# A change to a kernel

A Trainium2 kernel in raw Bass. Each change is traced through the code before it is run; then its result is given, and at the end why.

## The inputs

The reference program's inputs, by name, type and shape:

~~~text
x: float32 [4096, 512]
adj: int32 [4096, 4096]
L0_gnn_W: float32 [8, 512, 64]
L0_gnn_a1: float32 [8, 64]
L0_gnn_a2: float32 [8, 64]
L1_gnn_W: float32 [512, 512]
L1_gnn_a: float32 [1, 8, 128]
L2_gnn_W: float32 [512, 512]
L2_gnn_a_l: float32 [4, 128]
L2_gnn_a_r: float32 [4, 128]
L3_gnn_w_self: float32 [512, 512]
L3_gnn_w_neigh: float32 [512, 512]
~~~

## The kernel

This version passes the check below. Parts that the changes do not touch are left out, as marked.

~~~python
import concourse.bass as bass
from concourse import mybir
from contextlib import ExitStack
F32 = mybir.dt.float32
BF16 = mybir.dt.bfloat16
F16 = mybir.dt.float16
I32 = mybir.dt.int32
ALU = mybir.AluOpType
ACT = mybir.ActivationFunctionType
AX = mybir.AxisListType
N = 4096
F = 512
P = 128
NC = N // P
KC = F // P
EPS = 1e-5
SLOPE = 0.2
VSCALE = 512.0
ONE = 1
# ... lines 20 to 29 left out
        self.H = heads
        self.D = F // heads
# ... lines 32 to 38 left out
def load_adjacency(nc, adj, mask, mask_dram, ident_bf):
    ctx = ExitStack()
    with ctx:
        raw = [ctx.enter_context(nc.sbuf_tensor(f"adj_raw{b}", [P, N], I32)) for b in range(2)]
        one = [ctx.enter_context(nc.sbuf_tensor(f"adj_one{b}", [P, N], BF16)) for b in range(2)]
        G = 4
        odd = [ctx.enter_context(nc.sbuf_tensor(f"adj_odd{b}", [P, NC // 2, G * P], BF16)) for b in range(2)]
        turned = [[ctx.enter_context(nc.psum_tensor(f"adj_turned{b}{g}", [P, 8, P], BF16)) for g in range(4)]
                  for b in range(2)]
        sems = []
        def sem(name):
            sems.append(nc.alloc_semaphore(name))
            return sems[-1]
# ... lines 52 to 61 left out
        def _(sp):
            with sp.Fori(0, NC // 2) as t:
                for b in range(2):
                    sp.wait_ge(converted[b], ONE + t)
                    sp.dma_start(raw[b][:, :], adj[bass.ds((2 * t + b) * P, P), :]).then_inc(loaded[b], 16)
        @block.vector
        def _(dve):
            with dve.Fori(0, NC // 2) as t:
                for b in range(2):
# ... lines 71 to 74 left out
                    for g in range(2):
                        dve.wait_ge(bank_turned[b], ONE + 4 * t + g + 1)
                        nc.vector.tensor_copy(mask[:, 8 * g:8 * g + 8, bass.ds((2 * t + b) * P, P)],
                                              turned[b][g][:, :, :]).then_inc(kept[b], 1)
        @block.scalar
        def _(act):
            with act.Fori(0, NC // (2 * G)) as t:
                for s in range(2):
                    act.wait_ge(stored[s], ONE + 16 * t)
                    for c in range(G):
                        b = c % 2
                        for g in range(2, 4):
                            act.wait_ge(bank_turned[b], ONE + 4 * (4 * t + 2 * s + c // 2) + g + 1)
                            nc.scalar.activation(odd[s][:, 8 * (g - 2):8 * (g - 2) + 8, c * P:(c + 1) * P],
                                                 turned[b][g][:, :, :], ACT.Copy).then_inc(staged[b], 1)
# ... lines 90 to 92 left out
            for s in range(2):
                act.wait_ge(stored[s], ONE + 16 * (NC // (2 * G)))
        @block.tensor
        def _(pe):
            with pe.Fori(0, NC // 2) as t:
                for b in range(2):
# ... lines 99 to 101 left out
                    for g in range(4):
                        for c in range(8):
                            j = (2 * (8 * (g % 2) + c) + g // 2) * P
                            last = nc.tensor.transpose(turned[b][g][:, c, :], one[b][:, j:j + P], ident_bf[:, :])
                        last.then_inc(bank_turned[b], 1)
    free_semaphores(nc, sems)
class Norm:
    def __init__(self, nc, sb, sem, G):
        self.nc, self.G = nc, G
# ... lines 111 to 118 left out
        self.step = sem("norm_step")
        self.STEPS = G + 10
        self.ve_ready, self.ln_done, self.rs0_ready = sem("ve_ready"), sem("ln_done"), sem("rs0_ready")
        self.ready = sem("x_ready")
    def rows(self, dve, g, x, b):
        nc, G, step, base = self.nc, self.G, self.step, ONE + self.STEPS * g
        st, mt = self.stats, self.mt
        for c in range(G):
            nc.vector.bn_stats(st[:, c, :], x[:, b, c, :]).then_inc(step, 1)
        dve.wait_ge(self.ready, ONE + G * g)
        dve.wait_ge(step, base + G)
        nc.vector.tensor_tensor(mt[:, 0, :], st[:, :, 1], st[:, :, 4], ALU.subtract).then_inc(step, 1)
        nc.vector.tensor_tensor(mt[:, 1, :], st[:, :, 1], st[:, :, 4], ALU.add).then_inc(step, 1)
        nc.vector.tensor_tensor(mt[:, 2, :], st[:, :, 2], st[:, :, 5], ALU.add).then_inc(step, 1)
        dve.wait_ge(step, base + G + 3)
        nc.vector.tensor_tensor(mt[:, 3, :], mt[:, 0, :], mt[:, 0, :], ALU.mult).then_inc(step, 1)
        nc.vector.tensor_scalar(mt[:, 4, :], mt[:, 2, :], 1.0 / F, EPS, ALU.mult, ALU.add).then_inc(step, 1)
        nc.vector.tensor_scalar(self.mean[:, :], mt[:, 1, :], 0.5, None, ALU.mult).then_inc(step, 1)
        dve.wait_ge(step, base + G + 6)
        nc.vector.scalar_tensor_tensor(self.ve[:, :], mt[:, 3, :], 0.25, mt[:, 4, :], ALU.mult, ALU.add).then_inc(self.ve_ready, 1)
        dve.wait_ge(self.rs0_ready, ONE + g + 1)
        nc.vector.tensor_tensor(self.rt[:, 0, :], self.rs0[:, :], self.rs0[:, :], ALU.mult).then_inc(step, 1)
        dve.wait_ge(step, base + G + 6 + 1)
        nc.vector.tensor_tensor(self.rt[:, 1, :], self.rt[:, 0, :], self.ve[:, :], ALU.mult).then_inc(step, 1)
        dve.wait_ge(step, base + G + 6 + 2)
        nc.vector.tensor_scalar(self.rt[:, 2, :], self.rt[:, 1, :], -0.5, 1.5, ALU.mult, ALU.add).then_inc(step, 1)
        dve.wait_ge(step, base + G + 6 + 3)
        nc.vector.tensor_tensor(self.rs[:, :], self.rt[:, 2, :], self.rs0[:, :], ALU.mult).then_inc(step, 1)
        dve.wait_ge(step, base + G + 6 + 4)
        for c in range(G):
            nc.vector.tensor_scalar(x[:, b, c, :], x[:, b, c, :], self.mean[:, c:c + 1], self.rs[:, c:c + 1],
                                    ALU.subtract, ALU.mult).then_inc(self.ready, 1)
    def rsqrt(self, act, g):
        act.wait_ge(self.ve_ready, ONE + g + 1)
        self.nc.scalar.activation(self.lnv[:, :], self.ve[:, :], ACT.Ln).then_inc(self.ln_done, 1)
        act.wait_ge(self.ln_done, ONE + g + 1)
        self.nc.scalar.activation(self.rs0[:, :], self.lnv[:, :], ACT.Exp, scale=-0.5).then_inc(self.rs0_ready, 1)
def add_elu(nc, dve, g, xg, og, neg, sems):
    dve.wait_ge(sems["added"], ONE + 2 * g)
    nc.vector.tensor_scalar(neg[:, :, :], og, 0.0, None, ALU.min).then_inc(sems["neg"], 1)
    nc.vector.scalar_tensor_tensor(xg, og, 0.0, xg, ALU.max, ALU.add).then_inc(sems["added"], 1)
    dve.wait_ge(sems["exp"], ONE + g + 1)
    dve.wait_ge(sems["added"], ONE + 2 * g + 1)
    nc.vector.scalar_tensor_tensor(xg, neg[:, :, :], -1.0, xg, ALU.add, ALU.add).then_inc(sems["added"], 1)
def prepare(nc, lay, number, x_in, attn, elu, w, a_src, a_dst, x_out, v_dram, f1_dram, cols, ident):
    H, D = lay.H, lay.D
    f12, beta, ndelta, rowf = cols
    G = 4
    NG = NC // G
    ln = attn is not None
    LOADS = 16 * (2 if ln else 1)
    ctx = ExitStack()
    with ctx:
        def sb(name, shape, dt):
            return ctx.enter_context(nc.sbuf_tensor(f"{name}_{number}", shape, dt))
        def ps(name, shape, dt):
            return ctx.enter_context(nc.psum_tensor(f"{name}_{number}", shape, dt))
        sems = []
        def sem(name):
            sems.append(nc.alloc_semaphore(f"{name}_{number}"))
# ... lines 179 to 185 stand in the diff
            o = sb("o", [P, 2, G, F], F32)
            neg = wa_tmp
# ... lines 188 to 218 stand in the diff
        block = ctx.enter_context(nc.Block())
# ... lines 220 to 229 stand in the diff
                    .then_inc(w_loaded, 16)
# ... lines 231 to 244 stand in the diff
            dve.wait_ge(a_loaded, ONE + 32)
            for k in range(2):
                nc.vector.tensor_tensor(wa_tmp[:, :, :], w_sb[:, :, :],
                                        a_bc[:, k:k + 1, :].to_broadcast([P, KC, F]), ALU.mult).then_inc(wa_step, 1)
                dve.wait_ge(wa_step, ONE + 2 * k + 1)
                nc.vector.tensor_reduce(wa[:, :, k * H:(k + 1) * H],
# ... lines 251 to 257 stand in the diff
                    add_elu(nc, dve, g, xg, og, neg, eluw)
                else:
# ... lines 260 to 267 stand in the diff
                nc.vector.tensor_copy(beta[:, bass.ds(G * g, G), :, 0:H], ebr[:, :, :, :]).then_inc(rho_step, 1)
                dve.wait_ge(rho_step, ONE + 4 * g + 3)
# ... lines 270 to 309 stand in the diff
            dve.wait_ge(rf_step, ONE + 4)
# ... lines 311 to 386 stand in the diff
                    elif c == 0:
                        pe.wait_ge(x_loaded[b], ONE + LOADS * r + LOADS)
                    if c < 2:
                        pe.wait_ge(xT_ready, ONE + G * g)
                    else:
                        pe.wait_ge(xT_ready, ONE + G * g + c - 1)
# ... lines 393 to 420 stand in the diff
    f12, beta, ndelta, rowf = cols
    D1 = D + 1
    NB = CB // CPB
    BLOCKS = H * NIB
    U = 4
    ROUNDS = NC // U
    ctx = ExitStack()
    with ctx:
        def sb(name, shape, dt):
            return ctx.enter_context(nc.sbuf_tensor(f"{name}_{number}", shape, dt))
        sems = []
        def sem(name):
            sems.append(nc.alloc_semaphore(f"{name}_{number}"))
            return sems[-1]
        val = sb("val", [P, NC, VW], F16)
        f1b = [sb(f"f1b{b}", [P, 1, IB], F32) for b in range(2)]
        odd = [sb(f"odd{k}", [P, IB], BF16) for k in range(U // 2)]
        y = [sb(f"y{u}", [P, IB], BF16) for u in range(U)]
        S = [sb(f"S{b}", [P, IB], BF16) for b in range(2)]
        T = [sb(f"T{b}", [P, IB], BF16) for b in range(2)]
        part = sb("part", [P, 2, NB, CPB, D1], F32)
        res = part[:, 1, :, :, :].rearrange("p n q d -> p (n q d)")[:, 0:CB * D]
        rden = sb("rden", [P, NB, CPB], F32)
        acc = ctx.enter_context(nc.psum_tensor(f"acc_{number}", [P, NB, 512], F32))
# ... lines 445 to 455 left out
        v_v = v_dram[:, 0:H * VW].rearrange("(q c p) m -> q p c m", c=U, p=P)
        out_v = attn.rearrange("(b c p) f -> b p c f", c=CB, p=P)
        @block.sync
        def _(sp):
            def f1_load(h, ib, b):
                sp.dma_start(f1b[b][:, :, :], f1_dram[bass.ds(h, 1), ib * IB:(ib + 1) * IB].partition_broadcast(P))\
                    .then_inc(f1_loaded[b], 16)
            def v_load(h, q):
                sp.dma_start(val[:, bass.ds(q * U, U), :], v_v[q][:, :, bass.ds(h * VW, VW)])\
                    .then_inc(v_last_loaded if isinstance(q, int) and q == ROUNDS - 1 else v_loaded, 16)
            def odd_loads(m, ib, jq):
                for k in range(U // 2):
                    sp.wait_ge(z_ready[2 * k + 1], ONE + m * ROUNDS + jq)
                    sp.dma_start(odd[k][:, :], mask_dram[2 * jq + k][:, ib * IB:(ib + 1) * IB])\
                        .then_inc(odd_loaded[k], 16)
            def next_values(h, m, q):
                for u in range(U):
                    sp.wait_ge(st_used[u], ONE + m * ROUNDS + q + 1)
                v_load(h + 1, q)
            def store(h, ib, m):
                sp.wait_ge(res_ready, ONE + m + 1)
                sp.dma_start(out_v[ib][:, :, bass.ds(h * D, D)], res.rearrange("p (c d) -> p c d", c=CB)).then_inc(res_stored, 16)
            def head(h, first, last):
                for ib in range(NIB):
                    m = h * NIB + ib
                    odd_loads(m, ib, 1)
                    if not (first and ib == 0):
                        if ib == 0:
                            next_values(h - 1, m - 1, ROUNDS - 1)
                            store(h - 1, NIB - 1, m - 1)
                        else:
                            store(h, ib - 1, m - 1)
                        if not (last and ib == NIB - 1):
                            for u in range(U):
                                sp.wait_ge(y_ready[u], ONE + ROUNDS * m)
# ... lines 491 to 494 left out
                    with sp.Fori(2, ROUNDS) as jq:
                        odd_loads(m, ib, jq)
                        if ib == NIB - 1 and not last:
                            next_values(h, m, jq - 2)
                    if not (last and ib == NIB - 1):
# ... lines 500 to 508 left out
            with sp.Fori(1, H - 1) as h:
                head(h, False, False)
            head(H - 1, False, True)
            store(H - 1, NIB - 1, BLOCKS - 1)
            sp.wait_ge(res_stored, ONE + 16 * BLOCKS)
        @block.scalar
        def _(act):
            AHEAD = 2
            def sign(m, s, jq, u):
# ... lines 518 to 520 left out
                nc.scalar.activation(y[u][:, :], f1b[s][:, 0, :], ACT.Sign, bias=f12[:, U * jq + u, bass.ds(H + h, 1)])\
                    .then_inc(y_ready[u], 1)
            def t_part(m, jq):
# ... lines 524 to 526 left out
                nc.scalar.activation(T[u % 2][:, :], y[u][:, :], ACT.Relu, scale=ndelta[:, U * jq + u, bass.ds(h, 1)])\
                    .then_inc(t_ready[u], 1)
            def rounds(m, s, last):
# ... lines 530 to 614 left out
        def _(pe):
            def sums(m, jq):
                R = m * ROUNDS + jq
                for u in range(U):
                    for k, (M, ready) in enumerate(((S, s_ready), (T, t_ready))):
                        pe.wait_ge(ready[u], ONE + R + 1)
                        for c in range(CB):
                            at = (2 * (c % CPB) + k) * D1
                            for part_of in range(2):
                                v0 = (2 * k + part_of) * D1
                                last = nc.tensor.matmul(acc[:, c // CPB, at:at + D1], M[u % 2][:, c * P:(c + 1) * P],
# ... lines 626 to 639 left out
def last_layer(nc, x_in, attn, w_self, w_neigh, mask, mask_dram, y_dram, x_dram, out, ident, ident_bf):
    number = 3
    G = 4
    NG = NC // G
    ctx = ExitStack()
    with ctx:
        def sb(name, shape, dt):
            return ctx.enter_context(nc.sbuf_tensor(f"{name}_{number}", shape, dt))
# ... lines 648 to 653 left out
def self_product(nc, G, NG, x_in, attn, w_self, w_neigh, y_dram, x_dram, ident, r_bc, x0):
    ctx = ExitStack()
    with ctx:
        def sb(name, shape, dt):
            return ctx.enter_context(nc.sbuf_tensor(f"{name}_3a", shape, dt))
        def ps(name, shape, dt):
            return ctx.enter_context(nc.psum_tensor(f"{name}_3a", shape, dt))
        sems = []
        def sem(name):
            sems.append(nc.alloc_semaphore(f"{name}_3a"))
            return sems[-1]
# ... lines 665 to 670 left out
        neg = sb("neg", [P, G, F], F32)
        xT = sb("xT", [P, 2, KC, P], F32)
        ys = sb("ys", [P, 2, F], F32)
        norm = Norm(nc, sb, sem, G)
        eluw = {k: sem(f"elu_{k}") for k in ("neg", "exp", "added")}
        pT = [ps(f"pT{b}", [P, KC, P], F32) for b in range(2)]
        pW = [ps(f"pW{b}", [P, F], F32) for b in range(2)]
        w_loaded, rn_ready, rnb_ready, r_done, r_copied = (sem(n) for n in ("w_loaded", "rn_ready", "rnb_ready", "r_done", "r_copied"))
        w_turned, wT_ready = sem("w_turned"), sem("wT_ready")
        x_loaded = [sem(f"x_loaded{b}") for b in range(2)]
        x_stored = [sem(f"x_stored{b}") for b in range(2)]
        x0_ready = sem("x0_ready")
        turned = [sem(f"turned{b}") for b in range(2)]
        xT_ready, y_done, y_copied = sem("xT_ready"), sem("y_done"), sem("y_copied")
# ... lines 685 to 687 left out
        x_v = x_in.rearrange("(g c p) f -> g p c f", c=G, p=P)
        o_v = attn.rearrange("(g c p) f -> g p c f", c=G, p=P)
        xo_v = x_dram.rearrange("(g c p) f -> g p c f", c=G, p=P)
# ... lines 691 to 718 left out
        def _(act):
# ... lines 720 to 723 left out
            def products(g, r, b):
                act.wait_ge(x0_ready, ONE + g + 1)
                act.dma_start(xo_v[g], x[:, b, :, :]).then_inc(x_stored[b], 16)
                for c in range(G):
                    act.wait_ge(turned[b], ONE + G * r + c + 1)
                    act.wait_ge(y_done, ONE + G * g + c - 1 if c else ONE + G * g)
                    nc.scalar.activation(xT[:, c % 2, :, :], pT[c % 2][:, :, :], ACT.Copy).then_inc(xT_ready, 1)
                    act.wait_ge(y_done, ONE + G * g + c + 1)
                    act.wait_ge(y_stored[c % 2], ONE + 16 * (2 * g + c // 2))
                    nc.scalar.activation(ys[:, c % 2, :], pW[c % 2][:, :], ACT.Copy).then_inc(y_copied, 1)
                    act.wait_ge(y_copied, ONE + G * g + c + 1)
                    act.dma_start(y_v[G * g + c], ys[:, c % 2, :]).then_inc(y_stored[c % 2], 16)
# ... lines 736 to 753 left out
        def _(pe):
            pe.wait_ge(w_loaded, ONE + 32)
            for c in range(KC):
                if c >= 2:
                    pe.wait_ge(wT_ready, ONE + c - 1)
                for k in range(KC):
                    last = nc.tensor.transpose(pT[c % 2][:, k, :], w_rows[:, 0, k, c * P:(c + 1) * P], ident[:, :])
                last.then_inc(w_turned, 1)
            pe.wait_ge(rnb_ready, ONE + 1)
            for c in range(KC):
                last = nc.tensor.matmul(pW[0][:, c * P:(c + 1) * P], rn_b[:, c, :], ident[:, :], start=True, stop=True)
# ... lines 765 to 767 left out
            with pe.Fori(0, NG // 2) as r:
                for b in range(2):
                    g = 2 * r + b
                    for c in range(G):
# ... lines 772 to 776 left out
                        for kc in range(KC):
                            last = nc.tensor.transpose(pT[c % 2][:, kc, :], x[:, b, c, kc * P:(kc + 1) * P], ident[:, :])
# ... lines 779 to 784 left out
                        for kc in range(KC):
                            last = nc.tensor.matmul(pW[c % 2][:, :], xT[:, c % 2, kc, :], wT[:, kc, :],
# ... lines 787 to 789 left out
def neighbour_sums(nc, mask, mask_dram, ident_bf, x0, s_col):
    ctx = ExitStack()
    with ctx:
        def sb(name, shape, dt):
            return ctx.enter_context(nc.sbuf_tensor(f"{name}_3b", shape, dt))
        sems = []
        def sem(name):
            sems.append(nc.alloc_semaphore(f"{name}_3b"))
            return sems[-1]
# ... lines 799 to 801 left out
        acc = ctx.enter_context(nc.psum_tensor("acc_3b", [P, NC, 16], F32))
# ... lines 803 to 814 left out
        def _(dve):
# ... lines 816 to 821 left out
            nc.vector.tensor_tensor(rest[:, 1, :], rest[:, 0, :], parts[:, :, 1], ALU.subtract).then_inc(split, 1)
            dve.wait_ge(split, ONE + 4)
            nc.vector.tensor_copy(parts[:, :, 2], rest[:, 1, :]).then_inc(split, 1)
            for b in range(2):
                dve.wait_ge(used[b], ONE + NC // 4)
            nc.vector.tensor_reduce(s_col[:, :], acc[:, :, 0:3], AX.X, ALU.add).then_inc(summed, 1)
        @block.tensor
        def _(pe):
            def chunk(stationary, j):
                for c in range(NC):
                    last = nc.tensor.matmul(acc[:, c, 0:3], stationary[:, c * P:(c + 1) * P], parts[:, j, :],
                                            start=False, stop=False, skip_group_check=True)
                return last
            nc.tensor.matmul(acc[:, NC - 1, 14:16], ident_bf[:, :], ident_bf[:, 0:2], start=True, stop=True, skip_group_check=True)
            pe.wait_ge(split, ONE + 5)
            with pe.Fori(0, NC // 4) as t:
# ... lines 838 to 842 left out
def combine(nc, G, NG, y_dram, x_dram, r_bc, s_col, out):
    ctx = ExitStack()
    with ctx:
        def sb(name, shape, dt):
            return ctx.enter_context(nc.sbuf_tensor(f"{name}_3c", shape, dt))
        sems = []
        def sem(name):
            sems.append(nc.alloc_semaphore(f"{name}_3c"))
            return sems[-1]
        x = sb("x", [P, 2, G, F], F32)
        y = sb("y", [P, 2, G, F], F32)
        norm = Norm(nc, sb, sem, G)
# ... lines 855 to 859 left out
        x_v = x_dram.rearrange("(g c p) f -> g p c f", c=G, p=P)
# ... lines 861 to 863 left out
        def _(sp):
            with sp.Fori(0, NG // 2) as r:
                for b in range(2):
                    sp.wait_ge(stored[b], ONE + 16 * r)
                    sp.dma_start(x[:, b, :, :], x_v[2 * r + b]).then_inc(loaded[b], 16)
                    sp.dma_start(y[:, b, :, :], y_v[2 * r + b]).then_inc(loaded[b], 16)
        @block.scalar
        def _(act):
            with act.Fori(0, NG // 2) as r:
                for b in range(2):
                    g = 2 * r + b
                    norm.rsqrt(act, g)
                    act.wait_ge(norm.ready, ONE + G * g + G)
                    act.dma_start(out_v[g], x[:, b, :, :]).then_inc(stored[b], 16)
            for b in range(2):
                act.wait_ge(stored[b], ONE + 16 * (NG // 2))
        @block.vector
        def _(dve):
            with dve.Fori(0, NG // 2) as r:
                for b in range(2):
                    g = 2 * r + b
                    dve.wait_ge(loaded[b], ONE + 32 * r + 32)
                    for c in range(G):
                        nc.vector.scalar_tensor_tensor(y[:, b, c, :], r_bc[:, :], s_col[:, bass.ds(G * g + c, 1)],
                                                       y[:, b, c, :], ALU.mult, ALU.add).then_inc(y_step, 1)
# ... lines 889 to 892 left out
                    norm.rows(dve, g, x, b)
    free_semaphores(nc, sems)
def gat_kernel(nc, x, adj, W0, a1, a2, W1, a, W2, a_l, a_r, w_self, w_neigh, out):
    def dram(name, shape, dt):
        return nc.dram_tensor(name, shape, dt, kind="Internal").ap()
    f1_dram = dram("f1_rows", (8, N), F32)
    v_dram = dram("values", (N, 8 * 4 * 65), F16)
    attn = dram("attended", (N, F), F32)
    mask_dram = dram("mask_odd", (NC // 2, P, N), BF16)
    y_dram = dram("self_products", (N, F), F32)
    rows = [dram(f"rows{k}", (N, F), F32) for k in range(2)]
    ctx = ExitStack()
    with ctx:
        def sb(name, shape, dt):
            return ctx.enter_context(nc.sbuf_tensor(name, shape, dt))
        mask = sb("mask", [P, NC // 2, N], BF16)
        f12 = sb("f12", [P, NC, 16], F32)
        beta = sb("beta", [P, NC, 2, 8], BF16)
        rowf = sb("rowf", [P, NC, 16], F32)
        ndelta = sb("ndelta", [P, NC, 8], F32)
        ident = sb("ident", [P, P], F32)
        ident_bf = sb("ident_bf", [P, P], BF16)
        cols = (f12, beta, ndelta, rowf)
        made = ctx.enter_context(nc.semaphore("ident_made"))
        with nc.Block() as block:
            @block.gpsimd
            def _(pool):
                nc.gpsimd.memset(ident[:, :], 0.0).then_inc(made, 1)
                nc.gpsimd.memset(ident_bf[:, :], 0.0).then_inc(made, 1)
                pool.wait_ge(made, 2)
                for m in (ident, ident_bf):
                    nc.gpsimd.affine_select(out=m[:, :], in_=m[:, :], compare_op=ALU.not_equal, fill=1.0, base=0,
                                            pattern=[[-1, P]], channel_multiplier=1).then_inc(made, 1)
                pool.wait_ge(made, 4)
        eight, four = Layer(8), Layer(4)
        load_adjacency(nc, adj, mask, mask_dram, ident_bf)
        w0 = [W0[:, k * P:(k + 1) * P, :].rearrange("h k o -> k h o") for k in range(KC)]
        w1 = [W1[k * P:(k + 1) * P, :] for k in range(KC)]
        w2 = [W2[k * P:(k + 1) * P, :] for k in range(KC)]
        flat = [a1.rearrange("h o -> (h o)"), a2.rearrange("h o -> (h o)")]
        prepare(nc, eight, 0, x, None, False, w0, *flat, None, v_dram, f1_dram, cols, ident)
        attend(nc, eight, 0, mask, mask_dram, v_dram, f1_dram, attn, cols, ident_bf)
        flat = [a[0, :, k * 64:(k + 1) * 64] for k in range(2)]
        prepare(nc, eight, 1, x, attn, False, w1, *flat, rows[0], v_dram, f1_dram, cols, ident)
        attend(nc, eight, 1, mask, mask_dram, v_dram, f1_dram, attn, cols, ident_bf)
        flat = [m.rearrange("h o -> (h o)") for m in (a_l, a_r)]
        prepare(nc, four, 2, rows[0], attn, True, w2, *flat, rows[1], v_dram, f1_dram, cols, ident)
        attend(nc, four, 2, mask, mask_dram, v_dram, f1_dram, attn, cols, ident_bf)
        last_layer(nc, rows[1], attn, w_self, w_neigh, mask, mask_dram, y_dram, rows[0], out, ident, ident_bf)
_INS = ['x', 'adj', 'L0_gnn_W', 'L0_gnn_a1', 'L0_gnn_a2', 'L1_gnn_W', 'L1_gnn_a', 'L2_gnn_W', 'L2_gnn_a_l', 'L2_gnn_a_r',
        'L3_gnn_w_self', 'L3_gnn_w_neigh']
def kernel(**inputs):
    import numpy as np
# ... lines 946 to 952 stand in the diff
        arrays[f"in_{name}"] = a
        args.append(nc.dram_tensor(f"in_{name}", a.shape, mybir.dt.from_np(a.dtype), kind="ExternalInput").ap())
    args.append(nc.dram_tensor("out_0", (N, F), F32, kind="ExternalOutput").ap())
    gat_kernel(nc, *args)
    r = run_bass_kernel_spmd(nc, [arrays], core_ids=[0])
    return r.results[0]["out_0"]
~~~

## The check

Each version is built for the chip and then run in the instruction-level simulator with its race detector on. The run must end, and the outputs must be finite and agree with the reference within bounds. A version can fail by a data race, a semaphore race, a deadlock, NaN or inf, wrong values, a read of memory that it has not written, or a refusal by the build. The simulator fills memory that was never written with NaN and refuses most reads of bytes that still belong to an earlier tile. The race detector takes semaphore waits and drains, with what follows from them, as order. Queue order serves between TensorE's matmuls and transposes, except in the row-tile case below; on another engine it does not order a compute instruction's write after an earlier compute instruction's read, whatever the distance. It also counts as data races, when nothing orders them, two engines on one PSUM bank and 32-partition quadrant, reads included; two matmuls from different row tiles of one tiling mode into one bank and quadrant; and two Pool instructions in which different Q7 cores both read or both write the same 16 partitions, the cores being counted from each operand's start partition. A wait on an engine's compute instruction covers its earlier compute instructions. Most reads of SBUF or PSUM bytes last written under another tensor's name are refused, padding included.

## Change 1, to the kernel above

~~~diff
--- before.py
+++ after.py
@@ -179,7 +179,6 @@
             return sems[-1]
         w_sb = sb("w_sb", [P, KC, F], F32)
         wa_tmp = sb("wa_tmp", [P, KC, F], F32)
-        a_bc = sb("a_bc", [P, 2, F], F32)
         wa = sb("wa", [P, KC, 2 * H], F32)
         x = sb("x", [P, 2, G, F], F32)
         if ln:
@@ -188,31 +187,34 @@
             norm = Norm(nc, sb, sem, G)
             eluw = {k: sem(f"elu_{k}") for k in ("neg", "exp", "added")}
             x_ready = norm.ready
-        xT = sb("xT", [P, G, KC, P], F32)
-        fst = sb("fst", [P, G, 2 * H], F32)
-        fT = sb("fT", [2 * H, G, P], I32)
+        xT = sb("xT", [P, 2, G, KC, P], F32)
+        frows = sb("frows", [2 * H, G * P], F32)
+        f1out = sb("f1out", [2 * H, G * P], I32)
         ebd = sb("ebd", [P, G, 2, H], F32)
         ebr = sb("ebr", [P, G, 2, H], BF16)
         rec = sb("rec", [P, G, 2, H], F32)
         rho = sb("rho", [P, G, 2, H], F32)
         vf = [sb(f"vf{b}", [P, H, 2, D + 1], F32) for b in range(2)]
         vh = [sb(f"vh{b}", [P, H, 2, 2, D + 1], F16) for b in range(2)]
-        rfm = sb("rfm", [P, NC, H, 2], F32)
+        spare = [t[:, :, :, :].rearrange("p h k d -> p (h k d)") for t in vf]
+        a_bc = spare[0][:, 0:2 * F].rearrange("p (k f) -> p k f", k=2)
+        rfm = spare[1][:, 0:NC * H * 2].rearrange("p (c h k) -> p c h k", c=NC, h=H)
         pT = [ps(f"pT{b}", [P, KC, P], F32) for b in range(2)]
         pW = [ps(f"pW{c}", [P, F], F32) for c in range(G)]
-        pF = ps("pF", [P, G, P], F32)[:, :, 0:2 * H]
-        pFT_f = ps("pFT", [P, G, P], F32)[0:2 * H, :, :]
-        pFT = pFT_f.bitcast(I32)
+        pR = ps("pR", [P, G * P], F32)[0:2 * H, :]
+        pC = ps("pC", [P, G, P], F32)[:, :, 0:2 * H]
         w_loaded, a_loaded = sem("w_loaded"), sem("a_loaded")
-        wa_step, wa_ready = sem("wa_step"), sem("wa_ready")
+        wa_step = sem("wa_step")
         x_loaded = [sem(f"x_loaded{b}") for b in range(2)]
         x_stored = [sem(f"x_stored{b}") for b in range(2)]
         turned = [sem(f"turned{b}") for b in range(2)]
         xT_ready = sem("xT_ready")
-        f_done, f_copied = sem("f_done"), sem("f_copied")
-        fT_done, fT_copied, fT_stored = sem("fT_done"), sem("fT_copied"), sem("fT_stored")
-        wx_done, rho_step, v_ready = sem("wx_done"), sem("rho_step"), sem("v_ready")
-        high_ready, low_ready = sem("high_ready"), sem("low_ready")
+        pR_done, frows_ready, f1_ready, f1_stored = sem("pR_done"), sem("frows_ready"), sem("f1_ready"), sem("f1_stored")
+        pC_done, cols_ready, rho_step = sem("pC_done"), sem("cols_ready"), sem("rho_step")
+        wx_done = sem("wx_done")
+        v_ready = [sem(f"v_ready{c}") for c in range(G)]
+        high_ready = [sem(f"high_ready{b}") for b in range(2)]
+        low_ready = [sem(f"low_ready{b}") for b in range(2)]
         v_stored = [sem(f"v_stored{b}") for b in range(2)]
         rf_step, rf_ready = sem("rf_step"), sem("rf_ready")
         start_at_one(nc, sems)
@@ -220,10 +222,44 @@
         x_v = x_in.rearrange("(g c p) f -> g p c f", c=G, p=P)
         o_v = attn.rearrange("(g c p) f -> g p c f", c=G, p=P) if ln else None
         xo_v = x_out.rearrange("(g c p) f -> g p c f", c=G, p=P) if ln else None
-        f1_v = f1_dram[0:H, :].rearrange("h (g c p) -> g h c p", c=G, p=P)
+        f1_v = f1_dram[0:H, :].rearrange("h (g i) -> g h i", i=G * P)
         v_v = v_dram[:, 0:H * lay.VW].rearrange("(c p) m -> c p m", p=P)
+        def later(r, b, k):
+            return r + (b + k) // 2, (b + k) % 2
         @block.sync
         def _(sp):
+            def load(r, b):
+                sp.dma_start(x[:, b, :, :], x_v[2 * r + b]).then_inc(x_loaded[b], 16)
+                if ln:
+                    sp.dma_start(o[:, b, :, :], o_v[2 * r + b]).then_inc(x_loaded[b], 16)
+            def reload(r, b):
+                sp.wait_ge(turned[b], ONE + G * r)
+                if ln:
+                    sp.wait_ge(x_stored[b], ONE + 16 * r)
+                load(r, b)
+            def store_rows(r, b):
+                if ln:
+                    sp.wait_ge(x_ready, ONE + G * (2 * r + b) + G)
+                    sp.dma_start(xo_v[2 * r + b], x[:, b, :, :]).then_inc(x_stored[b], 16)
+            def store_f1(r, b):
+                sp.wait_ge(f1_ready, ONE + 2 * r + b + 1)
+                sp.dma_start(f1_v[2 * r + b], f1out[0:H, :].bitcast(F32)).then_inc(f1_stored, 16)
+            def store_values(r, b, c):
+                g = 2 * r + b
+                sp.wait_ge(low_ready[c % 2], ONE + 2 * g + c // 2 + 1)
+                sp.dma_start(v_v[G * g + c], vh[c % 2][:, :, :, :, :].rearrange("p h k s d -> p (h k s d)"))\
+                    .then_inc(v_stored[c % 2], 16)
+            def step(r, b, left):
+                if left >= 3:
+                    reload(*later(r, b, 3))
+                if left >= 2:
+                    store_rows(*later(r, b, 2))
+                store_values(r, b, 0)
+                store_values(r, b, 1)
+                if left >= 1:
+                    store_f1(*later(r, b, 1))
+                store_values(r, b, 2)
+                store_values(r, b, 3)
             for kc in range(KC):
                 dst = w_sb[:, kc, :]
                 sp.dma_start(dst if len(w[kc].shape) == 2 else dst.rearrange("p (h o) -> p h o", h=H), w[kc])\
@@ -231,14 +267,23 @@
             for k, a in enumerate((a_src, a_dst)):
                 dst = a_bc[:, k, :] if len(a.shape) == 1 else a_bc[:, k, :].rearrange("p (h o) -> p h o", h=H)
                 sp.dma_start(dst, a.partition_broadcast(P)).then_inc(a_loaded, 16)
-            with sp.Fori(0, NG // 2) as r:
-                for b in range(2):
-                    sp.wait_ge(turned[b], ONE + G * r)
-                    if ln:
-                        sp.wait_ge(x_stored[b], ONE + 16 * r)
-                    sp.dma_start(x[:, b, :, :], x_v[2 * r + b]).then_inc(x_loaded[b], 16)
-                    if ln:
-                        sp.dma_start(o[:, b, :, :], o_v[2 * r + b]).then_inc(x_loaded[b], 16)
+            load(0, 0)
+            load(0, 1)
+            store_rows(0, 0)
+            reload(1, 0)
+            store_rows(0, 1)
+            store_f1(0, 0)
+            with sp.Fori(0, NG // 2 - 2) as r:
+                for b in range(2):
+                    step(r, b, 3)
+            for g in range(NG - 4, NG):
+                step(g // 2, g % 2, NG - 1 - g)
+            if ln:
+                for b in range(2):
+                    sp.wait_ge(x_stored[b], ONE + 16 * (NG // 2))
+            sp.wait_ge(f1_stored, ONE + 16 * NG)
+            for b in range(2):
+                sp.wait_ge(v_stored[b], ONE + 16 * (NC // 2))
         @block.vector
         def _(dve):
             dve.wait_ge(w_loaded, ONE + 16 * KC)
@@ -251,7 +296,10 @@
                                         wa_tmp[:, :, :].rearrange("p k (h o) -> p k h o", h=H), AX.X, ALU.add)\
                     .then_inc(wa_step, 1)
                 dve.wait_ge(wa_step, ONE + 2 * k + 2)
-            def layernorm(g, r, b):
+            def layernorm(r, b):
+                if not ln:
+                    return
+                g = 2 * r + b
                 dve.wait_ge(x_loaded[b], ONE + LOADS * r + LOADS)
                 xg, og = x[:, b, :, :], o[:, b, :, :]
                 if elu:
@@ -260,8 +308,14 @@
                     nc.vector.tensor_tensor(xg, og, xg, ALU.add).then_inc(eluw["added"], 2)
                 dve.wait_ge(eluw["added"], ONE + 2 * g + 2)
                 norm.rows(dve, g, x, b)
-            def values(g):
-                dve.wait_ge(f_copied, ONE + 4 * g + 4)
+            def f1_rows(r, b):
+                g = 2 * r + b
+                dve.wait_ge(pR_done, ONE + g + 1)
+                dve.wait_ge(f1_stored, ONE + 16 * g)
+                nc.vector.tensor_scalar(f1out[:, :], pR.bitcast(I32), -2, None, ALU.bitwise_and).then_inc(f1_ready, 1)
+            def factors(r, b):
+                g = 2 * r + b
+                dve.wait_ge(cols_ready, ONE + 3 * g + 3)
                 nc.vector.tensor_copy(ebr[:, :, :, :], ebd[:, :, :, :]).then_inc(rho_step, 1)
                 dve.wait_ge(rho_step, ONE + 4 * g + 1)
                 nc.vector.reciprocal(rec[:, :, :, :], ebr[:, :, :, :]).then_inc(rho_step, 1)
@@ -270,40 +324,41 @@
                 nc.vector.scalar_tensor_tensor(rho[:, :, :, :], ebd[:, :, :, :], VSCALE, rec[:, :, :, :],
                                                ALU.mult, ALU.mult).then_inc(rho_step, 1)
                 dve.wait_ge(rho_step, ONE + 4 * g + 4)
-                for c in range(G):
-                    b = c % 2
-                    if c >= 2:
-                        dve.wait_ge(high_ready, ONE + G * g + c - 1)
-                        dve.wait_ge(low_ready, ONE + G * g + c - 1)
-                    else:
-                        dve.wait_ge(low_ready, ONE + G * g)
-                        dve.wait_ge(high_ready, ONE + G * g)
-                    nc.vector.tensor_copy(vf[b][:, :, :, D:D + 1],
-                                          rho[:, c, :, :].rearrange("p k (h o) -> p h k o", o=1)).then_inc(v_ready, 1)
-                    dve.wait_ge(wx_done, ONE + G * g + c + 1)
-                    for k in range(2):
-                        nc.vector.tensor_tensor(vf[b][:, :, k, 0:D], pW[c][:, :].rearrange("p (h o) -> p h o", h=H),
-                                                rho[:, c, k, :].rearrange("p (h o) -> p h o", o=1).to_broadcast([P, H, D]), ALU.mult)\
-                            .then_inc(v_ready, 1)
-                dve.wait_ge(fT_done, ONE + g + 1)
-                dve.wait_ge(fT_stored, ONE + 16 * g)
-                nc.vector.tensor_scalar(fT[:, :, :], pFT, -2, None, ALU.bitwise_and).then_inc(fT_copied, 1)
-            if ln:
-                layernorm(0, 0, 0)
-                with dve.Fori(0, NG // 2 - 1) as r:
-                    layernorm(2 * r + 1, r, 1)
-                    values(2 * r)
-                    layernorm(2 * r + 2, r + 1, 0)
-                    values(2 * r + 1)
-                layernorm(NG - 1, NG // 2 - 1, 1)
-                values(NG - 2)
-                values(NG - 1)
-            else:
-                with dve.Fori(0, NG) as g:
-                    values(g)
+            def values(r, b, c):
+                g, s = 2 * r + b, c % 2
+                dve.wait_ge(high_ready[s], ONE + 2 * g + c // 2)
+                dve.wait_ge(low_ready[s], ONE + 2 * g + c // 2)
+                nc.vector.tensor_copy(vf[s][:, :, :, D:D + 1],
+                                      rho[:, c, :, :].rearrange("p k (h o) -> p h k o", o=1)).then_inc(v_ready[c], 1)
+                dve.wait_ge(wx_done, ONE + G * g + c + 1)
+                for k in range(2):
+                    nc.vector.tensor_tensor(vf[s][:, :, k, 0:D], pW[c][:, :].rearrange("p (h o) -> p h o", h=H),
+                                            rho[:, c, k, :].rearrange("p (h o) -> p h o", o=1).to_broadcast([P, H, D]), ALU.mult)\
+                        .then_inc(v_ready[c], 1)
+            def step(r, b, left):
+                if left >= 2:
+                    layernorm(*later(r, b, 2))
+                factors(r, b)
+                values(r, b, 0)
+                values(r, b, 1)
+                if left >= 1:
+                    f1_rows(*later(r, b, 1))
+                values(r, b, 2)
+                values(r, b, 3)
+            layernorm(0, 0)
+            layernorm(0, 1)
+            f1_rows(0, 0)
+            with dve.Fori(0, NG // 2 - 1) as r:
+                for b in range(2):
+                    step(r, b, 2)
+            for b in range(2):
+                step(NG // 2 - 1, b, 1 - b)
+            for s in range(2):
+                dve.wait_ge(high_ready[s], ONE + NC // 2)
+                dve.wait_ge(low_ready[s], ONE + NC // 2)
             f1 = f12[:, :, 0:H]
-            for k, s in enumerate((1.0 - SLOPE, SLOPE - 1.0)):
-                nc.vector.tensor_scalar(rfm[:, :, :, k], f1, s, 0.0, ALU.mult, ALU.min).then_inc(rf_step, 1)
+            for k, m in enumerate((1.0 - SLOPE, SLOPE - 1.0)):
+                nc.vector.tensor_scalar(rfm[:, :, :, k], f1, m, 0.0, ALU.mult, ALU.min).then_inc(rf_step, 1)
             f2 = f12[:, :, H:2 * H]
             nc.vector.tensor_scalar(f2, f2, TINY, None, ALU.add).then_inc(rf_step, 1)
             nc.vector.tensor_scalar(ndelta[:, :, 0:H], beta[:, :, 1, 0:H], -1.0, None, ALU.mult).then_inc(rf_step, 1)
@@ -311,76 +366,72 @@
             nc.vector.tensor_scalar(f2.bitcast(I32), f2.bitcast(I32), 1, None, ALU.bitwise_or).then_inc(rf_step, 1)
         @block.scalar
         def _(act):
-            def rsqrt(g):
+            def rsqrt(r, b):
+                if not ln:
+                    return
                 if elu:
-                    act.wait_ge(eluw["neg"], ONE + g + 1)
+                    act.wait_ge(eluw["neg"], ONE + 2 * r + b + 1)
                     nc.scalar.activation(neg[:, :, :], neg[:, :, :], ACT.Exp).then_inc(eluw["exp"], 1)
-                norm.rsqrt(act, g)
-            def turn(g, r, b):
-                act.wait_ge(wx_done, ONE + G * g)
+                norm.rsqrt(act, 2 * r + b)
+            def rows_out(r, b):
                 for c in range(G):
+                    if c == 0 and not (isinstance(r, int) and r == 0):
+                        act.wait_ge(wx_done, ONE + G * (2 * r + b) - G)
                     act.wait_ge(turned[b], ONE + G * r + c + 1)
-                    nc.scalar.activation(xT[:, c, :, :], pT[c % 2][:, :, :], ACT.Copy).then_inc(xT_ready, 1)
-                act.wait_ge(f_done, ONE + g + 1)
-                act.wait_ge(fT_done, ONE + g)
-                nc.scalar.activation(fst[:, :, :], pF, ACT.Copy).then_inc(f_copied, 1)
-                nc.scalar.activation(f12[:, bass.ds(G * g, G), 0:2 * H], pF, ACT.Copy).then_inc(f_copied, 1)
+                    nc.scalar.activation(xT[:, b, c, :, :], pT[c % 2][:, :, :], ACT.Copy).then_inc(xT_ready, 1)
+            def scores_out(r, b):
+                g = 2 * r + b
+                act.wait_ge(pR_done, ONE + g + 1)
+                act.wait_ge(pC_done, ONE + g)
+                nc.scalar.activation(frows[:, :], pR, ACT.Copy).then_inc(frows_ready, 1)
+            def columns_out(r, b):
+                g = 2 * r + b
+                act.wait_ge(pC_done, ONE + g + 1)
                 act.wait_ge(rho_step, ONE + 4 * g)
-                nc.scalar.activation(ebd[:, :, 0, :], pF[:, :, H:2 * H], ACT.Exp).then_inc(f_copied, 1)
-                nc.scalar.activation(ebd[:, :, 1, :], pF[:, :, H:2 * H], ACT.Exp, scale=SLOPE).then_inc(f_copied, 1)
-            def high(g):
-                def store(c):
-                    act.wait_ge(low_ready, ONE + G * g + c + 1)
-                    act.dma_start(v_v[G * g + c], vh[c % 2][:, :, :, :, :].rearrange("p h k s d -> p (h k s d)"))\
-                        .then_inc(v_stored[c % 2], 16)
-                for c in range(G):
-                    b = c % 2
-                    act.wait_ge(v_stored[b], ONE + 16 * (2 * g + c // 2))
-                    act.wait_ge(v_ready, ONE + 3 * (G * g + c) + 3)
-                    nc.scalar.activation(vh[b][:, :, :, 0, :], vf[b][:, :, :, :], ACT.Copy).then_inc(high_ready, 1)
-                    if c:
-                        store(c - 1)
-                store(G - 1)
-                act.wait_ge(fT_copied, ONE + g + 1)
-                act.dma_start(f1_v[g], fT[0:H, :, :].bitcast(F32)).then_inc(fT_stored, 16)
-            def store_rows(g, r, b):
-                act.wait_ge(x_ready, ONE + G * (g + 1))
-                act.dma_start(xo_v[g], x[:, b, :, :]).then_inc(x_stored[b], 16)
-            def rows(g, r, b):
-                if ln:
-                    rsqrt(g)
-                    store_rows(g, r, b)
-            rows(0, 0, 0)
-            turn(0, 0, 0)
+                nc.scalar.activation(ebd[:, :, 0, :], pC[:, :, H:2 * H], ACT.Exp).then_inc(cols_ready, 1)
+                nc.scalar.activation(ebd[:, :, 1, :], pC[:, :, H:2 * H], ACT.Exp, scale=SLOPE).then_inc(cols_ready, 1)
+                nc.scalar.activation(f12[:, bass.ds(G * g, G), 0:2 * H], pC, ACT.Copy).then_inc(cols_ready, 1)
+            def high(r, b, c):
+                g, s = 2 * r + b, c % 2
+                act.wait_ge(v_stored[s], ONE + 16 * (2 * g + c // 2))
+                act.wait_ge(v_ready[c], ONE + 3 * g + 3)
+                nc.scalar.activation(vh[s][:, :, :, 0, :], vf[s][:, :, :, :], ACT.Copy).then_inc(high_ready[s], 1)
+            def step(r, b, left):
+                if left >= 1:
+                    rows_out(*later(r, b, 1))
+                if left >= 2:
+                    rsqrt(*later(r, b, 2))
+                high(r, b, 0)
+                high(r, b, 1)
+                if left >= 1:
+                    scores_out(*later(r, b, 1))
+                high(r, b, 2)
+                high(r, b, 3)
+                if left >= 1:
+                    columns_out(*later(r, b, 1))
+            rsqrt(0, 0)
+            rows_out(0, 0)
+            rsqrt(0, 1)
+            scores_out(0, 0)
+            columns_out(0, 0)
             with act.Fori(0, NG // 2 - 1) as r:
-                rows(2 * r + 1, r, 1)
-                high(2 * r)
-                turn(2 * r + 1, r, 1)
-                rows(2 * r + 2, r + 1, 0)
-                high(2 * r + 1)
-                turn(2 * r + 2, r + 1, 0)
-            rows(NG - 1, NG // 2 - 1, 1)
-            high(NG - 2)
-            turn(NG - 1, NG // 2 - 1, 1)
-            high(NG - 1)
-            if ln:
-                for b in range(2):
-                    act.wait_ge(x_stored[b], ONE + 16 * (NG // 2))
-            act.wait_ge(fT_stored, ONE + 16 * NG)
+                for b in range(2):
+                    step(r, b, 2)
             for b in range(2):
-                act.wait_ge(v_stored[b], ONE + 16 * (NC // 2))
+                step(NG // 2 - 1, b, 1 - b)
             act.wait_ge(rf_step, ONE + 5)
-            nc.scalar.activation(rowf[:, :, 0:2 * H], rfm[:, :, :, :].rearrange("p c h k -> p c (h k)"), ACT.Exp).then_inc(rf_ready, 1)
+            nc.scalar.activation(rowf[:, :, 0:2 * H], rfm.rearrange("p c h k -> p c (h k)"), ACT.Exp).then_inc(rf_ready, 1)
         @block.gpsimd
         def _(pool):
             with pool.Fori(0, NC // 2) as t:
-                for b in range(2):
-                    pool.wait_ge(high_ready, ONE + 2 * t + b + 1)
-                    nc.gpsimd.tensor_tensor(vh[b][:, :, :, 1, :], vf[b][:, :, :, :], vh[b][:, :, :, 0, :], ALU.subtract)\
-                        .then_inc(low_ready, 1)
+                for s in range(2):
+                    pool.wait_ge(high_ready[s], ONE + t + 1)
+                    nc.gpsimd.tensor_tensor(vh[s][:, :, :, 1, :], vf[s][:, :, :, :], vh[s][:, :, :, 0, :], ALU.subtract)\
+                        .then_inc(low_ready[s], 1)
         @block.tensor
         def _(pe):
-            def group(g, r, b):
+            def turn(r, b):
+                g = 2 * r + b
                 for c in range(G):
                     if ln:
                         pe.wait_ge(x_ready, ONE + G * g + c + 1)
@@ -393,28 +444,48 @@
                     for kc in range(KC):
                         last = nc.tensor.transpose(pT[c % 2][:, kc, :], x[:, b, c, kc * P:(kc + 1) * P], ident[:, :])
                     last.then_inc(turned[b], 1)
-                pe.wait_ge(f_copied, ONE + 4 * g)
+            def scores(r, b):
+                g = 2 * r + b
+                pe.wait_ge(xT_ready, ONE + G * g + G)
+                pe.wait_ge(frows_ready, ONE + g)
+                pe.wait_ge(f1_ready, ONE + g)
+                for kc in range(KC):
+                    last = nc.tensor.matmul(pR, wa[:, kc, :], xT[:, b, :, kc, :], start=kc == 0, stop=kc == KC - 1)
+                last.then_inc(pR_done, 1)
+            def columns(r, b):
+                g = 2 * r + b
+                pe.wait_ge(frows_ready, ONE + g + 1)
+                pe.wait_ge(cols_ready, ONE + 3 * g)
                 for c in range(G):
-                    pe.wait_ge(xT_ready, ONE + G * g + c + 1)
-                    for kc in range(KC):
-                        last = nc.tensor.matmul(pF[:, c, :], xT[:, c, kc, :], wa[:, kc, :], start=kc == 0, stop=kc == KC - 1)
-                last.then_inc(f_done, 1)
-                for c in range(G):
-                    if c == 0:
-                        pe.wait_ge(v_ready, ONE + 3 * G * g)
-                    for kc in range(KC):
-                        last = nc.tensor.matmul(pW[c][:, :], xT[:, c, kc, :], w_sb[:, kc, :],
-                                                start=kc == 0, stop=kc == KC - 1)
-                    last.then_inc(wx_done, 1)
-                pe.wait_ge(f_copied, ONE + 4 * g + 1)
-                pe.wait_ge(fT_copied, ONE + g)
-                for c in range(G):
-                    last = nc.tensor.transpose(pFT_f[:, c, :], fst[:, c, :], ident[:, :])
-                last.then_inc(fT_done, 1)
+                    last = nc.tensor.matmul(pC[:, c, :], frows[:, c * P:(c + 1) * P], ident[0:2 * H, 0:2 * H],
+                                            start=True, stop=True)
+                last.then_inc(pC_done, 1)
+            def products(r, b, c):
+                pe.wait_ge(v_ready[c], ONE + 3 * (2 * r + b))
+                for kc in range(KC):
+                    last = nc.tensor.matmul(pW[c][:, :], xT[:, b, c, kc, :], w_sb[:, kc, :],
+                                            start=kc == 0, stop=kc == KC - 1)
+                last.then_inc(wx_done, 1)
+            def step(r, b, left):
+                if left >= 1:
+                    turn(*later(r, b, 1))
+                products(r, b, 0)
+                products(r, b, 1)
+                if left >= 1:
+                    scores(*later(r, b, 1))
+                products(r, b, 2)
+                products(r, b, 3)
+                if left >= 1:
+                    columns(*later(r, b, 1))
             pe.wait_ge(wa_step, ONE + 4)
-            with pe.Fori(0, NG // 2) as r:
-                for b in range(2):
-                    group(2 * r + b, r, b)
+            turn(0, 0)
+            scores(0, 0)
+            columns(0, 0)
+            with pe.Fori(0, NG // 2 - 1) as r:
+                for b in range(2):
+                    step(r, b, 1)
+            for b in range(2):
+                step(NG // 2 - 1, b, 1 - b)
     free_semaphores(nc, sems)
 def attend(nc, lay, number, mask, mask_dram, v_dram, f1_dram, attn, cols, ident_bf):
     H, D, VW, IB, NIB, CB, CPB = lay.H, lay.D, lay.VW, lay.IB, lay.NIB, lay.CB, lay.CPB
@@ -946,7 +1017,7 @@
     import concourse.bacc as bacc
     from concourse.bass_utils import run_bass_kernel_spmd
     nc = bacc.Bacc("TRN2", target_bir_lowering=False, num_devices=1,
-                   dynamic_dma_scratch_size=4096)
+                   dynamic_dma_scratch_size=64)
     arrays, args = {}, []
     for name in _INS:
         a = np.ascontiguousarray(inputs[name])
~~~

### Trace

1. The diff, in order.
 - Allocation: `a_bc` leaves its own tensor and becomes a view of `vf[0]`. `rfm` becomes a view of `vf[1]`. `xT` gains a slot dimension of 2. `fst` and `fT` give way to `frows` and `f1out`. PSUM `pF` and `pFT` give way to `pC` and `pR`. `v_ready`, `high_ready` and `low_ready` are split.
 - Sync: all loads and stores move to this queue, with steps reaching up to three groups ahead.
 - Vector: `layernorm`, `f1_rows`, `factors`, `values`, plus a final wait before `rfm`.
 - Scalar: `rows_out`, `scores_out`, `columns_out`, `high`; stores removed.
 - Pool: per-slot semaphores.
 - Tensor: `turn`, `scores`, `columns`, `products`.
 - Host: DMA scratch goes from 4096 to 64.

2. Does SBUF hold it? The totals are close, so they are added per partition. The outer tensors are 131072+2048+1024+2048+1024+512+256 = 137984. With `ln` and H=8, `prepare` takes w_sb 8192, wa_tmp 8192, wa 256, x 16384, o 16384, xT 16384, frows 2048, f1out 2048, ebd/ebr/rec/rho 896, vf 8320 and vh 8320, which is 87424. The norm columns add about 304, their exact shapes being left out. The sum is about 225712. The Trainium skill's SBUF page gives 224 KiB = 229376 active, less the scratch. At 64 bytes some 3600 remain; at 4096 it would not have fitted. No printed line issues a Pool DMA that needs the ring. Whether the builder accepts 64 is not shown.

3. PSUM: `pT` takes 2 banks, `pW` 4, `pR` 1 and `pC` 1, which is 8 exactly. It fits.

4. Do the views fit and stay ordered? `vf` holds 8*2*65 = 1040 elements, or 4*2*129 = 1032 for H=4. `a_bc` needs 1024 and `rfm` at most 512. `a_bc` is written by DMA under the `vf` name and read after `a_loaded` reaches ONE+32. Its last reader is followed by `dve.wait_ge(wa_step, ...)` before `values` writes `vf[0]`. `rfm` is written after `high_ready[s]` and `low_ready[s]` reach ONE+16. Each slot gets two increments a group over 8 groups, which is 16, so both the Scalar and Pool readers of `vf[1]` are done.

5. `xT` reuse: `rows_out` for group g waits for `wx_done` at ONE+4g-4, so the products through group g-2 are over. These PE instructions follow the scores of g-2 in order. For g=1 the value is ONE, and slot 1 is fresh. For g=2 it is ONE+4, meaning group 0's four products are done. Slot 0 is free.

6. Shapes: `scores` uses lhsT `wa[:, kc, :]` [128,2H] and rhs `xT[:, b, :, kc, :]` [128,4,128], giving 512 columns in [2H,512], one bank. `columns` uses lhsT `frows[:, c*P:(c+1)*P]` [2H,128] and the identity [2H,2H], giving [128,2H]. The four `start=True` groups in bank `pC` are single matmuls; by the skill's PSUM page the flag clears bits, not data, so nothing is lost.

7. Who touches bank `pR`? PE writes it and ends with `last.then_inc(pR_done, 1)`. Scalar reads it with `nc.scalar.activation(frows[:, :], pR, ACT.Copy)`. Vector reads it with `nc.vector.tensor_scalar(f1out[:, :], pR.bitcast(I32), -2, ...)`. Both reads cover partitions 0 to 2H-1, quadrant 0. In the old code `pF` was read by Scalar only and `pFT` by Vector only. The question is whether any wait keeps the two new readers apart.

8. First trip, layer 0, where `ln` is false. `layernorm` and `rsqrt` return at once. Vector reaches `f1_rows(0, 0)` and waits `pR_done` >= 2 and `f1_stored` >= 1, the second being met from the start. Scalar finishes `rows_out(0, 0)`, then `scores_out(0, 0)` waits `pR_done` >= 2 and `pC_done` >= 1, again met from the start. PE's single increment brings `pR_done` to 2 and releases both. Vector never waits on `frows_ready` here, and Scalar never waits on `f1_ready`. Both instructions then read 512 columns of the same bank and quadrant.

9. A middle trip, for group g+1 inside `step`. Vector runs `values(r, b, 1)` and then `f1_rows`, waiting on `pR_done` and `f1_stored` >= ONE+16(g+1), an event of the previous store. Scalar runs `high(r, b, 1)` and then `scores_out`, waiting on `pR_done` and `pC_done` of the previous group. `high` depends on Vector's `v_ready[1]`, which comes before `f1_rows` and so does not cover it. Vector's next wait on Scalar is `high_ready` in `values(r, b, 2)`, after `f1_rows`. PE's next `scores` waits for both readers, which guards the overwrite but not read against read. The last trip, the scores of group 7, has the same form.

10. Could another chain order them? `columns` waits `frows_ready`, then `pC_done` releases `columns_out`, and `factors` on Vector waits `cols_ready`. All of that lies after `f1_rows` on Vector. Sync's `store_f1` waits `f1_ready`, and Scalar reads nothing from that store. No chain orders the pair. The skill's PSUM page says ScalarE-read with VectorE-read on one bank and quadrant collides, and the check counts such a pair.

11. Remaining places. `pC` is read by Scalar only, and PE rewrites it after `cols_ready` reaches ONE+3g. `pW[c]` is read by Vector only and is guarded by `v_ready[c]` at ONE+3g. `frows` is overwritten after `pC_done` at ONE+g. Sync's prologue waits need only groups 0 and 1: `reload(1, 0)` needs `turned[0]` at ONE+4, which group 0's turning gives, and `store_f1(0, 0)` needs `f1_ready` at ONE+1. No cycle appears before the first `pR` reads.

12. Weighing: space, view lifetimes and slot counts close. The 64-byte scratch leaves a small chance of refusal. The two unordered readers of `pR` occur in every group of every `prepare`, first in layer 0, on every schedule. The forecast is a PSUM bank conflict between Scalar and Vector, reported as a data race.

Verdict before the run: it fails with a data race (chance of passing: 7 in 100).

### Result

The version failed with a data race.

~~~text
PsumBankConflict: PSUM bank conflict (core 0): DVE READ(pR_0) and the earlier Activation READ(pR_0) both use PSUM bank 6, partitions 0-31, and nothing orders them: the earlier instruction is Activation instruction #77 and engine DVE is only synchronized with Activation instructions through #76.
Prior Instruction I-899 : ACT Activation wait:S[pC_done_0]>=1 out=[dt.float32@frows_0_set:[[512, 16], [1, 512]]] in=[dt.float32@pR_0_set:[[512, 16], [1, 512]], 0, 1, 0] func=ActivationFunctionType.Copy  update:S[frows_ready_0]++1
Current Instruction I-660 : DVE TensorScalarPtr wait:S[f1_stored_0]>=1 out=[dt.int32@f1out_0_set:[[512, 16], [1, 512]]] in=[dt.int32@pR_0_set:[[512, 16], [1, 512]], -2] op0=AluOpType.bitwise_and reverse0=False op1=AluOpType.bypass reverse1=False apply_transpose=False is_tensor_scalar_addr=False is_scalar_tensor_tensor=False is_tensor_tensor_scan=False negate_second_output=False  update:S[f1_ready_0]++1
~~~

## Trying a fix

Steps 7 to 10 found this fault: Activation I-899 copies `pR` to `frows`, DVE I-660 masks `pR` into `f1out`, both in bank 6, partitions 0-31, and `pR_done` releases both. A repair can order them; delaying `f1_rows` by `frows_ready` covers every group, since all its calls share that body.

~~~diff
--- before.py
+++ after.py
@@ -312,4 +312,5 @@
                 g = 2 * r + b
                 dve.wait_ge(pR_done, ONE + g + 1)
+                dve.wait_ge(frows_ready, ONE + g + 1)
                 dve.wait_ge(f1_stored, ONE + 16 * g)
                 nc.vector.tensor_scalar(f1out[:, :], pR.bitcast(I32), -2, None, ALU.bitwise_and).then_inc(f1_ready, 1)
~~~

Each Vector read of `pR` now follows Scalar's copy of the same group, and `scores` already waits for both readers before rewriting the bank. No cycle arises: `scores_out` for group g+1 needs `values(r, b, 0)` and `values(r, b, 1)`, which stand before `f1_rows`. The next `frows_ready` increment follows the earlier one through `columns` and `pC_done`. What may still fail is a later phase that the first fault hid, or values changed by the new score layout. Chance of passing: 77 in 100.

The patched version passed the check.

The pass confirms that one added wait is enough: Scalar's copy of `pR` now ends before Vector's masking of the same group begins, in every group. No deadlock or second fault appeared; the patched version was not run on a chip. This cures the fault. It gives up the overlap of the two reads, and Vector can no longer mask a group before Scalar has reached and finished `scores_out` for it. The `pR_done` wait above it is now redundant. The opposite order, a wait for `f1_ready` in `scores_out`, would be another place; no run tested it.

## Why change 1 failed

The rule, that two engines may not be unordered on one bank and quadrant even as readers, comes from the check and from the Trainium skill's PSUM page. Before the change `pF` had only Scalar as reader and `pFT` only Vector.

A chip would likely be harmed (not run): the PSUM page measures ScalarE-read against VectorE-read as an error with mostly wrong data, and one increment releases both here.

The trace in hindsight. The forecast was right. Steps 7 and 8 decided it, and step 10 excluded an indirect chain. Step 1 says that all loads and stores move to the Sync queue; the loads were there before the change, and only the stores moved, from Scalar. The bank in the message is the one that step 3's order of 2 `pT` and 4 `pW` banks gives `pR`. The 225712 bytes of step 2 rest partly on a guess of about 304 for the norm columns, whose shapes are left out. Its doubt whether the builder takes a scratch of 64 is settled by the result: the kernel built, and the patched version keeps that setting.

To carry over. When a change gives one PSUM bank and 32-partition quadrant both a Scalar and a Vector reader, check that a wait, or a chain of waits, orders the two reads against each other, since a shared wait on the matmul and a guard on the next overwrite do not.
